# A change to a kernel

A Trainium2 kernel in Tile. Each change is traced through the code before it is run; then its result is given, and at the end why.

## The inputs

From the reference program:

~~~python
kernel_name = 'mk_perceiver_d1_seqx_r2_412ca3'
~~~

The reference program's inputs, by name, type and shape:

~~~text
x: float32 [16, 64, 512]
ctx_1024: float32 [16, 512, 512]
mask_BxS2_bf1: bool [16, 512]
L0_xattn_g_x: float32 [512]
L0_xattn_b_x: float32 [512]
L0_xattn_g_l: float32 [512]
L0_xattn_b_l: float32 [512]
L0_xattn_w_q: float32 [512, 512]
L0_xattn_w_kv: float32 [512, 1024]
L0_xattn_w_out: float32 [512, 512]
L0_xattn_g_o: float32 [512]
L0_xattn_b_o: float32 [512]
L0_attn_Wq: float32 [512, 512]
L0_attn_Wk: float32 [512, 512]
L0_attn_Wv: float32 [512, 512]
L0_attn_Wo: float32 [512, 512]
L0_attn_lambda_q1: float32 [32]
L0_attn_lambda_k1: float32 [32]
L0_attn_lambda_q2: float32 [32]
L0_attn_lambda_k2: float32 [32]
L0_attn_ln_w: float32 [64]
L0_attn_ln_b: float32 [64]
L0_ffn_w_gate: float32 [1408, 512]
L0_ffn_w_up: float32 [1408, 512]
L0_ffn_w_down: float32 [512, 1408]
~~~

## The kernel

This version passes the check below. Parts that the changes do not touch are left out, as marked.

~~~python
import math
from contextlib import ExitStack
import concourse.bass as bass
import concourse.tile as tile
from concourse import mybir
from concourse.masks import make_identity
from concourse._compat import with_exitstack
F32 = mybir.dt.float32
F32R = mybir.dt.float32r
U32 = mybir.dt.uint32
U8 = mybir.dt.uint8
AF = mybir.ActivationFunctionType
ALU = mybir.AluOpType
AX = mybir.AxisListType
PSUM = bass.MemoryType.PSUM
DRAM = bass.MemoryType.DRAM
P = 128
D = 512
KC = D // P
B = 16
S = 64
N = 512
NJ = N // P
NT = B * S // P
FF = 1408
NF = FF // P
BLK = 16
CHUNKS = [(at, min(D, FF - at)) for at in range(0, FF, D)]
MASKED = 3.0e38
BIG = 3.4e38
LN_EPS = 1e-5
RMS_EPS = 1e-8
HEAD_DIM = 32
LAMBDA_INIT = 0.8 - 0.6 * math.exp(-0.3 * 12)
MAGIC = 1.5 * 2.0**22
SHADE = 2.0**-21
def f32(t):
    return t.bitcast(F32)
class Common:
    def __init__(self, ctx, tc):
        nc = tc.nc
        self.tc, self.nc = tc, nc
        const = ctx.enter_context(tc.tile_pool(name="const", bufs=1))
        self.const = const
        self.ident = const.tile([P, P], F32, tag="ident", name="ident")
        make_identity(nc, self.ident)
        self.mhalf = const.tile([P, 8], F32, tag="mhalf", name="mhalf")
        nc.gpsimd.memset(self.mhalf, -0.5)
        self.mmagic = const.tile([P, 1], F32, tag="mmagic", name="mmagic")
        nc.gpsimd.memset(self.mmagic, -MAGIC)
        self.x_mv = const.tile([P, NT, 2], F32, tag="x_mv", name="x_mv")
        self.x = [const.tile([P, D], F32, tag=f"x{t}", name=f"x{t}") for t in range(NT)]
        self.small = ctx.enter_context(tc.tile_pool(name="small", bufs=4))
        self.slots = ctx.enter_context(tc.tile_pool(name="slots", bufs=1))
        self.ps_mm = ctx.enter_context(tc.tile_pool(name="ps_mm", bufs=3, space=PSUM))
        self.ps_tr = ctx.enter_context(tc.tile_pool(name="ps_tr", bufs=2, space=PSUM))
        self.ps_sim = ctx.enter_context(tc.tile_pool(name="ps_sim", bufs=1, space=PSUM))
        self.ps_av = ctx.enter_context(tc.tile_pool(name="ps_av", bufs=1, space=PSUM))
    def slot(self, n, name, dt=F32R, shape=(P, KC, D)):
        return self.slots.tile(list(shape), dt, tag=f"s{n}", name=name)
    def mm(self, name):
        return self.ps_mm.tile([P, D], F32, tag="mm", name=name)
    def tr(self, name):
        return self.ps_tr.tile([P, D], F32, tag="tr", name=name)
    def product(self, ps, parts, ks, start=True, stop=True):
        terms = [(0, 2), (0, 3), (1, 2)]
        n, last = 0, len(terms) * len(ks) - 1
        for i, j in terms:
            for k in ks:
                p = parts(k)
                self.nc.tensor.matmul(
                    ps, lhsT=p[i], rhs=p[j], start=start and n == 0, stop=stop and n == last
                )
                n += 1
    def split(self, hi, lo, src, by=None):
        self.nc.scalar.copy(hi, src)
        (by or self.nc.vector).tensor_tensor(lo, src, f32(hi), ALU.subtract)
    def halves(self, raw, hi, lo, src, by=None):
        self.nc.sync.dma_start(raw, src.rearrange("(k p) n -> p k n", p=P))
        for k in range(KC):
            self.split(hi[:, k, :], lo[:, k, :], raw[:, k, :], by)
        return hi, lo
    def rstd(self, var, n, eps, scale, name):
        nc = self.nc
        r = self.small.tile([P, n], F32, tag=f"rstd{n}", name=f"rstd_{name}")
        nc.gpsimd.tensor_scalar(r, var, scale, eps, ALU.mult, ALU.add)
        nc.gpsimd.tensor_tensor(r, r, self.mhalf[:, :n], ALU.pow)
        return r
    def moments(self, src, name, out=None):
        nc = self.nc
        st = self.small.tile([P, 6], F32, tag="st", name=f"st_{name}")
        mv = out if out is not None else self.small.tile([P, 2], F32, tag="mv", name=f"mv_{name}")
        nc.vector.bn_stats(st, src)
        nc.vector.bn_aggr(mv, st)
        r = mv[:, 1:2]
        nc.gpsimd.tensor_scalar(r, r, 1.0, LN_EPS, ALU.mult, ALU.add)
        self.last = nc.gpsimd.tensor_tensor(r, r, self.mhalf[:, :1], ALU.pow).ins
# ... lines 98 to 104 stand in the diff
                pt[:, c * P : (c + 1) * P], src[:, c * P : (c + 1) * P], self.ident
            )
    def fp4(self, pool, w, n, name, by=None, tag="q_e"):
        nc = self.nc
        by = by or nc.vector
        nb = n // BLK
        def blocks(t):
            return t.rearrange("p (n b) -> p n b", b=BLK)
        def spread(t):
            return t.unsqueeze(2).to_broadcast([P, nb, BLK])
        m = self.small.tile([P, nb], F32, tag="q_m", name=f"qm_{name}")
        s = self.small.tile([P, nb], F32, tag="q_s", name=f"qs_{name}")
        e = pool.tile([P, n], F32, tag=tag, name=f"qe_{name}")
        nc.vector.tensor_reduce(m, blocks(w), AX.X, ALU.max, apply_absolute_value=True)
        nc.vector.tensor_scalar(s, m, 1.0 / 6.0, 1e-12, ALU.mult, ALU.max)
        nc.vector.tensor_scalar(m, s, 1.0 + SHADE, None, ALU.mult)
        nc.vector.reciprocal(m, m)
        by.tensor_tensor(blocks(w), blocks(w), spread(m), ALU.mult)
        nc.vector.tensor_scalar(
            e.bitcast(U32), w.bitcast(U32), 0x7F800000, None, ALU.bitwise_and
        )
        nc.scalar.activation(e, e, AF.Relu, bias=self.mmagic, scale=MAGIC)
        nc.vector.scalar_tensor_tensor(w, e, MAGIC, w, ALU.add, ALU.add)
        nc.vector.scalar_tensor_tensor(w, w, MAGIC, e, ALU.subtract, ALU.subtract)
        by.tensor_tensor(blocks(w), blocks(w), spread(s), ALU.mult)
GB = 4
GT = GB // 2
class Scratch:
    def __init__(self, ctx, tc):
        pool = ctx.enter_context(tc.tile_pool(name="scratch", bufs=1, space=DRAM))
        def dram(name, shape):
            return pool.tile(shape, F32, tag=name, name=name)
        self.q = [dram(f"q_d{g}", [P, GB, KC, 2, S]) for g in range(B // GB)]
        self.k = [dram(f"k_d{g}", [P, GB, KC, 2, S]) for g in range(B // GB)]
        self.v = [dram(f"v_d{p}", [P, D]) for p in range(NT)]
        self.mr = [dram(f"mr_d{b}", [1, 2 * N]) for b in range(B)]
        self.gu = {
            (w, c): dram(f"{w}_d{c}", [P, 2, KC, n])
            for w in ("g", "u")
            for c, (_, n) in enumerate(CHUNKS)
        }
        self.dn = [dram(f"d_d{c}", [P, 2, n // P, D]) for c, (_, n) in enumerate(CHUNKS)]
class Quantise:
    def __init__(self, cm, sc, w1, w2, i):
        self.cm, self.sc, self.w1, self.w2 = cm, sc, w1, w2
        self.jobs = [(w, i["w_gate" if w == "g" else "w_up"], n, None) for n in range(NF) for w in "gu"]
        self.jobs += [("d", i["w_down"], r, c) for c in range(len(CHUNKS)) for r in range(KC)]
        self.jobs.reverse()
        self.ready = []
    def quantise(self, count=1):
        for _ in range(min(count, len(self.jobs))):
            job = which, src, r, c = self.jobs.pop()
            at, n = (0, D) if c is None else CHUNKS[c]
            w = self.w2.tile([P, D], F32, tag="tri", bufs=3, name=f"qw_{which}_{r}_{c}")[:, :n]
            self.cm.nc.sync.dma_start(w, src[r * P : (r + 1) * P, at : at + n])
            self.cm.fp4(self.w1, w, n, f"{which}_{r}_{c}")
            self.ready.append((job, w))
    def store(self, count=1):
        cm, nc = self.cm, self.cm.nc
        for _ in range(min(count, len(self.ready))):
            (which, _, r, c), w = self.ready.pop(0)
            nk = KC if c is None else CHUNKS[c][1] // P
            pt = cm.tr(f"qt_{which}_{r}_{c}")
            cm.transpose_chunks(pt, w, nk)
            hl = self.w1.tile([P, 2, KC, P], F32R, tag="q_hl", name=f"qhl_{which}_{r}_{c}")[:, :, :nk, :]
            cm.split(hl[:, 0], hl[:, 1], pt[:, : nk * P].rearrange("p (k n) -> p k n", n=P))
            if which == "d":
                dst = self.sc.dn[c][:, :, :, r * P : (r + 1) * P]
            else:
                cc, off = divmod(r, KC)
                dst = self.sc.gu[which, cc][:, :, :, off * P : (off + 1) * P]
            for h in range(2):
                nc.gpsimd.dma_start(dst[:, h], f32(hl[:, h]))
class Context:
    def __init__(self, cm, sc, i, gx, bx):
        self.cm, self.sc, self.i, self.gx, self.bx = cm, sc, i, gx, bx
        self.nat, self.mv, self.raw, self.mr, self.done = {}, {}, {}, {}, {}
    def load(self, b):
        if b < B:
            self.nat[b] = self.cm.slot(11, f"nat_{b}", F32)
            self.cm.nc.sync.dma_start(self.nat[b], self.i["ctx"][b].rearrange("(p j) d -> p j d", j=NJ))
            self.mv[b] = self.cm.small.tile([P, NJ, 2], F32, tag="cmv", name=f"cmv_{b}")
    def stats(self, b, j):
        if b < B:
            nc = self.cm.nc
            st = self.cm.small.tile([P, 6], F32, tag="st", name=f"cst_{b}_{j}")
            nc.vector.bn_stats(st, self.nat[b][:, j, :])
            nc.vector.bn_aggr(self.mv[b][:, j, :], st)
    def spread(self, b):
        if b >= B:
            return
        cm, nc, mv = self.cm, self.cm.nc, self.mv.pop(b)
        self.nat.pop(b)
        self.raw[b] = cm.slot(10, f"raw_{b}", F32)
        nc.sync.dma_start(self.raw[b], self.i["ctxT"][b].rearrange("(c p) n -> p c n", p=P))
        st = cm.small.tile([P, 2, NJ], F32, tag="mrs", name=f"mrs_{b}")
        nc.gpsimd.tensor_scalar(st[:, 1, :], mv[:, :, 1], 1.0, LN_EPS, ALU.mult, ALU.add)
        nc.gpsimd.tensor_tensor(st[:, 1, :], st[:, 1, :], cm.mhalf[:, :NJ], ALU.pow)
        nc.gpsimd.tensor_copy(st[:, 0, :], mv[:, :, 0])
        with nc.allow_non_contiguous_dma(reason="a few words for each partition"):
            nc.gpsimd.dma_start(self.sc.mr[b].rearrange("o (s p j) -> p (o s) j", s=2, j=NJ), st)
        self.mr[b] = cm.slots.tile([P, 2, N], F32, tag="mr", name=f"mr_{b}")
        nc.sync.dma_start(
            self.mr[b].rearrange("p s t -> p (s t)"), self.sc.mr[b].to_broadcast([P, 2 * N])
        )
    def chunk(self, b, c):
        if b >= B:
            return
        cm, nc = self.cm, self.cm.nc
        if c == 0:
            at = 6 + 2 * (b % 2)
            self.done[b] = cm.slot(at, f"xh_{b}"), cm.slot(at + 1, f"xl_{b}")
        hi, lo = (t[:, c, :] for t in self.done[b])
        t, mr = self.raw[b][:, c, :], self.mr[b]
        g, o = self.gx[:, c : c + 1], self.bx[:, c : c + 1]
        nc.gpsimd.tensor_tensor(t, t, mr[:, 0, :], ALU.subtract)
        nc.vector.scalar_tensor_tensor(t, t, g, mr[:, 1, :], ALU.mult, ALU.mult)
        nc.scalar.activation(hi, t, AF.Identity, bias=o)
        nc.vector.scalar_tensor_tensor(lo, t, o, f32(hi), ALU.add, ALU.subtract)
        if c == KC - 1:
            self.raw.pop(b), self.mr.pop(b)
class CrossWeights:
    def __init__(self, cm, i):
        self.cm, self.i = cm, i
# ... lines 229 to 231 left out
    def load(self, *names):
        nc = self.cm.nc
        with nc.allow_non_contiguous_dma(reason="a vector onto partitions"):
            for name in names:
                t = getattr(self, name.replace("_", ""))
                nc.sync.dma_start(t, self.i[name].rearrange("(c p) -> p c", p=P))
class SelfConstants:
    def __init__(self, cm, i):
        self.cm, self.i = cm, i
        nc, const = cm.nc, cm.const
        self.cos = const.tile([P, HEAD_DIM], F32, tag="cos", name="cos")
        self.sin = const.tile([P, HEAD_DIM], F32, tag="sin", name="sin")
        self.neglam = const.tile([P, 1], F32, tag="neglam", name="neglam")
        self.lnwb = const.tile([P, 2], F32, tag="lnwb", name="lnwb")
    def load(self):
        cm, nc, i = self.cm, self.cm.nc, self.i
        nc.sync.dma_start(self.cos, i["cos"])
        nc.sync.dma_start(self.sin, i["sin"])
        lv = cm.const.tile([P, 4, HEAD_DIM], F32, tag="lv", name="lv")
        for n, name in enumerate(("lq1", "lq2", "lk1", "lk2")):
            nc.sync.dma_start(lv[:, n, :], i[name].partition_broadcast(P))
        nc.vector.tensor_tensor(lv[:, :2, :], lv[:, :2, :], lv[:, 2:, :], ALU.mult)
        dots = cm.const.tile([P, 2], F32, tag="dots", name="dots")
        nc.vector.tensor_reduce(dots, lv[:, :2, :], AX.X, ALU.add)
        nc.scalar.activation(dots, dots, AF.Exp)
        nc.vector.tensor_tensor(self.neglam, dots[:, 1:2], dots[:, 0:1], ALU.subtract)
        nc.vector.tensor_scalar(self.neglam, self.neglam, -LAMBDA_INIT, None, ALU.add)
        with nc.allow_non_contiguous_dma(reason="a vector onto partitions"):
            for n, name in enumerate(("ln_w", "ln_b")):
                for h in range(2):
                    nc.sync.dma_start(
                        self.lnwb[h * S : (h + 1) * S, n : n + 1],
                        i[name].rearrange("(p o) -> p o", o=1),
                    )
        nc.vector.tensor_scalar_mul(self.lnwb, self.lnwb, 1.0 - LAMBDA_INIT)
def latents(tc, cm, sc, i, cw, cx, sa):
    with ExitStack() as ctx:
        _latents(ctx, tc, cm, sc, i, cw, cx, sa)
def _latents(ctx, tc, cm, sc, i, cw, cx, sa):
    nc = tc.nc
    pool = ctx.enter_context(tc.tile_pool(name="l_1", bufs=1, reuse_waits="tile"))
    for p in range(GT):
        nc.sync.dma_start(cm.x[p], i["x"][p * P : (p + 1) * P, :])
    def weight(name, hi, lo, src, by=None):
        for k in range(KC):
            raw = pool.tile([P, D], F32, tag="raw", bufs=6, name=f"raw_{name}_{k}")
            nc.sync.dma_start(raw, src[k * P : (k + 1) * P, :])
            cm.split(hi[:, k, :], lo[:, k, :], raw, by)
        return hi, lo
    wq_h = pool.tile([P, KC, D], F32R, tag="wqh", name="wqh")
    wq_l = pool.tile([P, KC, D], F32R, tag="wql", name="wql")
    w_k = cw.w_k = cm.slot(0, "wkh"), cm.slot(1, "wkl")
# ... lines 284 to 294 stand in the diff
            lns[g] = tuple(
                pool.tile([P, KC, GT * P], F32R, tag=f"ln{h}", bufs=2, name=f"ln{h}_{g}") for h in "hl"
            )
        pt = cm.tr(f"lt_{p}")
        cm.transpose_chunks(pt, zs.pop(p), KC)
# ... lines 300 to 309 stand in the diff
    def by_latent(ps):
        return ps.rearrange("p (b q) -> p b q", q=S)
    def queries(g):
        hi, lo = lns[g]
        st = pool.tile([P, GB, KC, 2, S], F32R, tag="qst", bufs=2, name=f"qst_{g}")
        for m in range(KC):
            cols = slice(m * P, (m + 1) * P)
            ps = cm.mm(f"lq_{g}_{m}")[:, : GT * P]
            cm.product(
                ps, lambda k: (wq_h[:, k, cols], wq_l[:, k, cols], hi[:, k, :], lo[:, k, :]), range(KC)
            )
            src = by_latent(ps)
            nc.scalar.mul(st[:, :, m, 0, :], src, S**-0.5)
            nc.vector.scalar_tensor_tensor(
                st[:, :, m, 1, :], src, S**-0.5, f32(st[:, :, m, 0, :]), ALU.mult, ALU.subtract
            )
        nc.gpsimd.dma_start(sc.q[g], f32(st))
    def keys(g):
        hi, lo = lns[g]
        st = pool.tile([P, GB, KC, 2, S], F32R, tag="kst", bufs=1, name=f"kst_{g}")
        for m in range(KC):
            cols = slice(m * P, (m + 1) * P)
            ps = cm.mm(f"lk_{g}_{m}")[:, : GT * P]
            cm.product(
                ps,
# ... lines 335 to 337 left out
            cm.split(st[:, :, m, 0, :], st[:, :, m, 1, :], by_latent(ps))
        nc.gpsimd.dma_start(sc.k[g], f32(st))
    def values(g):
        hi, lo = lns[g]
        for n in range(GT):
            p = g * GT + n
            rows = slice(n * P, (n + 1) * P)
            ps = cm.mm(f"lv_{p}")
            cm.product(
                ps,
                lambda k: (hi[:, k, rows], lo[:, k, rows], w_v[0][:, k, :], w_v[1][:, k, :]),
                range(KC),
            )
# ... lines 351 to 361 stand in the diff
    for g in range(last + 1):
        nxt = range((g + 1) * GT, min((g + 2) * GT, NT))
        for p in nxt:
            nc.sync.dma_start(cm.x[p], i["x"][p * P : (p + 1) * P, :])
        if g == 0:
            with tc.issue_after(cm.last):
                weight("wk", *w_k, i["w_kv"][:, :D], nc.gpsimd)
                weight("wv", *w_v, i["w_kv"][:, D:], nc.gpsimd)
            cx.load(0)
        queries(g)
        for p in nxt:
            norm(p)
        keys(g)
        for p in nxt:
            turn(p)
        values(g)
        if g == 0:
            for j in range(NJ):
                cx.stats(0, j)
            cx.spread(0)
            cx.load(1)
        elif g == 1:
            weight("wo", *cw.w_o, i["w_out"], nc.gpsimd)
        elif g == 2:
            for c in range(KC):
                cx.chunk(0, c)
            sa.load()
    for j in range(NJ):
        cx.stats(1, j)
    cx.spread(1)
    cx.load(2)
def cross_attention(tc, cm, sc, i, cw, cx, w1, w2, att):
    nc = tc.nc
    quant = Quantise(cm, sc, w1, w2, i)
    w_k, w_v, w_o = cw.w_k, cw.w_v, cw.w_o
    masks, qs = [], []
    for e in range(2):
# ... lines 399 to 437 stand in the diff
            ps,
            lambda k: (w_k[0][:, k, cols], w_k[1][:, k, cols], hi[:, k, :], lo[:, k, :]),
            range(KC),
        )
        kT = (w1, w2)[m % 2].tile([P, 2, N + S], F32R, tag=f"kT{m % 2}", name=f"kT_{b}_{m}")
        cm.split(kT[:, 0, ctx_cols], kT[:, 1, ctx_cols], ps)
        nc.vector.tensor_copy(kT[:, :, lat_cols], f32(st["kl"][:, m, :, :]))
        st["k", m] = kT
    def values(b, t):
        hi, lo = cx.done[b]
        cols = slice(t * P, (t + 1) * P)
        ps = cm.mm(f"pv_{b}_{t}")
        cm.product(
            ps,
# ... lines 452 to 454 left out
        v = w1.tile([P, D], F32, tag="v", bufs=4, name=f"v_{b}_{t}")
        nc.scalar.copy(v, ps)
        state[b]["v"].append(v)
    def softmax(b, m):
        st = state[b]
        e = b % 2
        q, kT = qs[e], st.pop(("k", m))
        ps = cm.ps_sim.tile([P, 2, D], F32, tag="sim", name=f"sim_{b}_{m}")
        half = (N + S) // 2
        for h in range(2):
            cols = slice(h * half, (h + 1) * half)
            cm.product(
                ps[:, h, :half],
# ... lines 468 to 511 stand in the diff
            for h in range(2):
                half = slice(h * S, (h + 1) * S)
                at = (2 * m + h) * S
                nc.tensor.matmul(
                    st["av"][half, m, :],
                    lhsT=w[:, half],
                    rhs=v[:, at : at + S],
# ... lines 519 to 521 left out
    def collect(b):
        p, e = divmod(b, 2)
        st = state.pop(b)
        rt = cm.small.tile([P, KC], F32, tag="rt", name=f"rt_{b}")
        nc.vector.reciprocal(rt, st["tot"])
        if e == 0:
            state["o", p] = w1.tile([P, KC, 2, S], F32, tag="o", bufs=2, name=f"o_{p}")
        o = state["o", p]
        for h in range(2):
            rows = slice(h * S, (h + 1) * S)
            nc.vector.tensor_tensor(
                o[e * S : (e + 1) * S, :, h, :],
                st["av"][rows],
                rt[rows].unsqueeze(2).to_broadcast([S, KC, S]),
                ALU.mult,
            )
# ... lines 538 to 544 stand in the diff
        ol = w2.tile([P, KC, P], F32R, tag="ol", name=f"ol_{p}")
        cm.split(oh, ol, pt.rearrange("p (k n) -> p k n", n=P))
        state["oT", p] = oh, ol
    def out_product(p):
        oh, ol = state.pop(("oT", p))
        po = cm.mm(f"po_{p}")
        cm.product(
            po, lambda k: (oh[:, k, :], ol[:, k, :], w_o[0][:, k, :], w_o[1][:, k, :]), range(KC)
        )
        z = w2.tile([P, D], F32, tag="one", name=f"oz_{p}")
        cm.normalize(z, po, f"o_{p}")
        nc.gpsimd.tensor_tensor(z, z, rows_o["g_o"], ALU.mult)
        nc.gpsimd.tensor_tensor(z, z, rows_o["b_o"], ALU.add)
        nc.gpsimd.tensor_tensor(cm.x[p], cm.x[p], z, ALU.add)
        cm.moments(cm.x[p], f"a_{p}", cm.x_mv[:, p, :])
    begin(0)
    for b in range(B):
        done = (b - 2) // 2 if b >= 2 and b % 2 == 0 else None
        for m in range(KC):
            keys(b, m)
            if m >= 1:
                softmax(b, m - 1)
# ... lines 567 to 575 stand in the diff
        begin(b + 1)
        for t in range(NJ):
            values(b, t)
            if t == 0:
                softmax(b, KC - 1)
            if t <= 1:
                turn(b, t + 2)
            if t == 2:
                turn_latents(b)
            cx.stats(b + 2, t)
            if t < (3 if b % 4 == 0 else 2):
                quant.quantise()
        cx.spread(b + 2)
        cx.load(b + 3)
# ... lines 590 to 595 left out
    out_turn(NT - 1)
    att.project(0, "Wk")
    out_product(NT - 1)
class SelfAttention:
    def __init__(self, cm, i, sa, w1, w2):
        self.cm, self.nc, self.i, self.sa, self.w1, self.w2 = cm, cm.nc, i, sa, w1, w2
        self.k_bd, self.w_bd, self.W, self.st = [], [], {}, {}
# ... lines 603 to 605 left out
    def weight(self, name, at):
        cm = self.cm
        raw = cm.slot(10, f"{name}r", F32)
        self.W[name] = cm.halves(
            raw, cm.slot(at, f"{name}h"), cm.slot(at + 1, f"{name}l"), self.i[name], self.nc.gpsimd
        )
    def begin(self):
        cm, w1 = self.cm, self.w1
        self.k_bd.append(self.zeros(cm.slot(11, "k_bd0", F32, (P, 2, KC, 4, S))))
        self.weight("Wq", 6)
        self.weight("Wk", 0)
        for n in range(2):
            tag = ("four1", "kT0")[n]
            self.w_bd.append(self.zeros(w1.tile([P, 8, P], F32, tag=tag, name=f"w_bd{n}")))
        self.norm(0)
        self.norm(1)
        self.turn(0)
        self.weight("Wv", 8)
        self.weight("Wo", 2)
        self.k_bd.append(self.zeros(cm.slot(4, "k_bd1", F32, (P, 2, KC, 4, S))))
    def rope(self, ps, name):
        nc, w1, sa = self.nc, self.w1, self.sa
# ... lines 628 to 646 left out
    def norm(self, t):
        cm = self.cm
        z = self.w2.tile([P, D], F32, tag="tri", bufs=3, name=f"z_{t}")
        cm.normalize(z, cm.x[t], f"a_{t}", cm.x_mv[:, t, :])
        self.st["z", t] = z
    def turn(self, t):
        cm, w2 = self.cm, self.w2
        pt = cm.tr(f"zt_{t}")
        cm.transpose_chunks(pt, self.st.pop(("z", t)), KC)
        zh = w2.tile([P, KC, P], F32R, tag="two_h", bufs=2, name=f"zh_{t}")
        zl = w2.tile([P, KC, P], F32R, tag="two_l", bufs=2, name=f"zl_{t}")
        cm.split(zh, zl, pt.rearrange("p (k n) -> p k n", n=P))
        self.st["zT", t] = zh, zl
    def project(self, t, name):
        zh, zl = self.st["zT", t]
        ps = self.cm.mm(f"{name}_{t}")
# ... lines 663 to 672 left out
    def turn_qk(self, t):
        cm, nc = self.cm, self.nc
        pt = cm.tr(f"kt_{t}")
        cm.transpose_chunks(pt, self.st.pop(("Wk", t)), KC)
        for s in range(4):
            rows = slice(s * 32, (s + 1) * 32)
            dst = self.k_bd[t % 2][rows, :, :, s, :].rearrange("p e c t -> p c e t")
            nc.scalar.copy(dst, pt[rows].rearrange("p (c e t) -> p c e t", c=KC, e=2))
        pt = cm.tr(f"qt_{t}")
        cm.transpose_chunks(pt, self.st.pop(("Wq", t)), KC)
        qT = self.w1.tile([P, KC, P], F32, tag="q_e", name=f"qT_{t}")
        nc.scalar.copy(qT, pt.rearrange("p (k n) -> p k n", n=P))
        self.st["qT", t] = qT
    def scores(self, t):
        qT = self.st.pop(("qT", t))
        ps = self.cm.ps_sim.tile([P, KC, 4 * S], F32, tag="sim", name=f"sc_{t}")
        for c in range(KC):
            for e in range(2):
                rows = slice(e * S, (e + 1) * S)
# ... lines 692 to 699 left out
    def softmax(self, t):
        nc, small = self.nc, self.cm.small
        sc = self.st.pop(("sc", t))
        def spread(a):
            return a.unsqueeze(2).to_broadcast([P, 16, S])
# ... lines 705 to 708 left out
        nc.scalar.activation(ex, ex, AF.Exp, scale=HEAD_DIM**-0.25)
# ... lines 710 to 712 left out
        second = sm.rearrange("p (h c) -> p h c", c=2)[:, :, 1]
        nc.vector.tensor_scalar_mul(second, second, self.sa.neglam)
        nc.vector.tensor_tensor(ex, ex, spread(sm), ALU.mult)
        both = ex.rearrange("p (h c) t -> p h c t", c=2)
        for e, by in enumerate((nc.vector, nc.gpsimd)):
            rows = slice(e * S, (e + 1) * S)
            by.tensor_tensor(
                self.w_bd[t % 2][rows, :, rows], both[rows, :, 0, :], both[rows, :, 1, :], ALU.add
            )
    def turn_w(self, t):
        cm, nc = self.cm, self.nc
        wb = self.w_bd[t % 2]
        wbT = self.w2.tile([P, 8, P], F32, tag="four0", name=f"wbT_{t}")
        for g in range(2):
            half = slice(4 * g, 4 * g + 4)
            pt = cm.tr(f"wt_{t}_{g}").rearrange("p (h n) -> p h n", n=P)
            for h in range(4):
                nc.tensor.transpose(pt[:, h, :], wb[:, 4 * g + h, :], cm.ident)
            nc.scalar.copy(wbT[:, half, :], pt)
        self.st["wT", t] = wbT
    def weigh(self, t):
        cm, nc = self.cm, self.nc
        v, wbT = self.st.pop(("v", t)), self.st.pop(("wT", t))
# ... lines 736 to 744 left out
        o = self.w1.tile([P, 8, S], F32, tag="oh", name=f"on_{t}")
        nc.scalar.activation(o, po, AF.Square)
        ms = cm.small.tile([P, 8], F32, tag="ms", name=f"ms_{t}")
        nc.vector.tensor_reduce(ms, o, AX.X, ALU.add)
        r = cm.rstd(ms, 8, RMS_EPS, 1.0 / S, f"o_{t}")
        nc.vector.tensor_tensor(o, po, r.unsqueeze(2).to_broadcast([P, 8, S]), ALU.mult)
        self.st["o", t] = o
    def turn_o(self, t):
        cm, nc, sa = self.cm, self.nc, self.sa
        o = self.st.pop(("o", t))
        pt = cm.tr(f"ot_{t}")
        cm.transpose_chunks(pt, o.rearrange("p h d -> p (h d)"), KC)
        oT = self.w2.tile([P, KC, P], F32, tag="ol", name=f"oT_{t}")
        nc.scalar.activation(
            oT,
            pt.rearrange("p (k n) -> p k n", n=P),
            AF.Identity,
# ... lines 762 to 769 stand in the diff
    def out(self, t):
        cm = self.cm
        oh, ol = self.st.pop(("oT", t))
        ps = cm.mm(f"wo_{t}")
        wh, wl = self.W["Wo"]
        cm.product(
            ps, lambda k: (oh[:, k, :], ol[:, k, :], wh[:, k, :], wl[:, k, :]), range(KC)
        )
        self.nc.vector.tensor_tensor(cm.x[t], ps, cm.x[t], ALU.add)
    def rest(self, then):
        for n in range(NT + 3):
            now = n < NT
            if 0 < n < NT:
                self.project(n, "Wq")
            if 0 <= n - 2 < NT:
                self.weigh(n - 2)
            if 0 < n < NT:
                self.project(n, "Wk")
            if n + 1 < NT:
                self.turn(n + 1)
            if 0 <= n - NT < 2:
# ... lines 791 to 796 stand in the diff
            if 0 <= n - 2 < NT:
                self.turn_o(n - 2)
            if now:
                self.scores(n)
                self.softmax(n)
            if 0 <= n - 1 < NT:
                self.turn_w(n - 1)
            if n + 2 < NT:
                self.norm(n + 2)
class FeedForward:
    def __init__(self, tc, cm, sc, w2, out):
        self.tc, self.cm, self.nc, self.sc, self.w2, self.out = tc, cm, tc.nc, sc, w2, out
        self.W, self.st = {}, {}
        self.steps = [(t, c) for t in range(2) for c in range(2)] + [(t, 2) for t in range(2)]
        self.steps += [(t, c) for t in range(2, NT) for c in range(len(CHUNKS))]
    def weights(self, c, pool=None):
        at = {
            ("g", 0): (10, 5),
            ("u", 0): (6, 7),
            ("d", 0): (0, 1),
            ("g", 1): (8, 9),
            ("u", 1): (11, 4),
            ("d", 1): (2, 3),
        }
        for w in ("g", "u", "d"):
            src = self.sc.dn[c] if w == "d" else self.sc.gu[w, c]
            for h in range(2):
                shape = list(src.shape)[:1] + list(src.shape)[2:]
                name = f"{w}T{c}{h}"
                if pool is None:
                    t = self.cm.slot(at[w, c][h], name, F32R, shape)
                else:
                    t = pool.tile(shape, F32R, tag=name, name=name)
                self.nc.sync.dma_start(f32(t), src[:, h])
                self.W[w, c, h] = t
    def norm(self, t):
        cm, w2 = self.cm, self.w2
        z = w2.tile([P, D], F32, tag=("g_o", "b_o")[t % 2], name=f"fz_{t}")
        cm.normalize(z, cm.x[t], f"f_{t}")
        cm.fp4(w2, z, D, f"x_{t}", self.nc.gpsimd, tag="one")
        self.st["z", t] = z
    def turn(self, t):
# ... lines 839 to 845 stand in the diff
        t, c = s
        xh, xl = self.st["x", t]
        wh, wl = self.W[w, c, 0], self.W[w, c, 1]
        self.cm.product(
            ps, lambda k: (xh[:, k, :], xl[:, k, :], wh[:, k, :], wl[:, k, :]), range(KC)
        )
    def gate(self, n, s):
        cm = self.cm
        t, c = s
        width = CHUNKS[c][1]
        if n % 2:
            both = cm.ps_sim.tile([P, 2, D], F32, tag="sim", name=f"gu_{t}_{c}")
            self.st["gu", s] = [both[:, w, :width] for w in range(2)]
        else:
            self.st["gu", s] = [cm.mm(f"{w}_{t}_{c}")[:, :width] for w in "gu"]
        self.half(s, "g", self.st["gu", s][0])
    def up(self, s):
        nc, w2 = self.nc, self.w2
        t, c = s
        width = CHUNKS[c][1]
        pg, pu = self.st.pop(("gu", s))
        self.half(s, "u", pu)
        h = w2.tile([P, D], F32, tag="tri", bufs=3, name=f"h_{t}_{c}")[:, :width]
        nc.scalar.activation(h, pg, AF.Silu)
        nc.vector.tensor_tensor(h, pu, h, ALU.mult)
        self.cm.fp4(w2, h, width, f"h_{t}_{c}", tag="one")
        self.st["h", s] = h
    def turn_h(self, s):
        cm, w2 = self.cm, self.w2
# ... lines 875 to 877 left out
        pt = cm.tr(f"ht_{t}_{c}")
        cm.transpose_chunks(pt, self.st.pop(("h", s)), nk)
        hh = w2.tile([P, KC, P], F32R, tag="two_h", bufs=2, name=f"hh_{t}_{c}")[:, :nk, :]
        hl = w2.tile([P, KC, P], F32R, tag="two_l", bufs=2, name=f"hl_{t}_{c}")[:, :nk, :]
        cm.split(hh, hl, pt[:, :n].rearrange("p (k n) -> p k n", n=P))
        self.st["hT", s] = hh, hl
    def down(self, s):
        cm, nc = self.cm, self.nc
        t, c = s
        nk = CHUNKS[c][1] // P
        last = c == len(CHUNKS) - 1
        if c == 0:
            if t == 1:
                self.st["dn", t] = cm.mm(f"dn_{t}")
            else:
                self.st["dn", t] = cm.ps_av.tile([P, D], F32, tag="av", name=f"dn_{t}")
        ps = self.st["dn", t]
        hh, hl = self.st.pop(("hT", s))
        wh, wl = self.W["d", c, 0], self.W["d", c, 1]
        cm.product(
            ps,
# ... lines 899 to 901 left out
            stop=last,
        )
        if last:
            y = self.w2.tile([P, D], F32, tag="ol", name=f"y_{t}")
            nc.vector.tensor_tensor(y, ps, cm.x[t], ALU.add)
            nc.sync.dma_start(self.out[t * P : (t + 1) * P, :], y)
    def before(self, n):
        if n == 0:
            self.weights(0)
# ... lines 911 to 918 stand in the diff
        if s:
            self.gate(n, s)
        if 0 <= n - 2 < len(self.steps):
            self.turn_h(self.steps[n - 2])
        if s:
            self.up(s)
            if s in ((0, 0), (1, 0)) or (s[1] == 2 and 2 <= s[0] < NT - 2):
                self.norm(s[0] + 2)
        if 0 <= n - 3:
            self.down(self.steps[n - 3])
# ... lines 929 to 937 stand in the diff
    cm = Common(ctx, tc)
    sc = Scratch(ctx, tc)
    cw = CrossWeights(cm, i)
    cx = Context(cm, sc, i, cw.gx, cw.bx)
    sa = SelfConstants(cm, i)
    latents(tc, cm, sc, i, cw, cx, sa)
    w2 = ctx.enter_context(tc.tile_pool(name="work_2", bufs=1, reuse_waits="tile"))
    ff = FeedForward(tc, cm, sc, w2, out)
    with tc.tile_pool(name="work_1", bufs=1, reuse_waits="tile") as w1:
        att = SelfAttention(cm, i, sa, w1, w2)
        cross_attention(tc, cm, sc, i, cw, cx, w1, w2, att)
        att.rest(ff.before)
    ff.rest(ctx.enter_context(tc.tile_pool(name="f_w", bufs=1, reuse_waits="tile")))
_INS = {
    "x": "x",
    "ctx": "ctx_1024",
    "mask": "mask_BxS2_bf1",
    "g_x": "L0_xattn_g_x",
    "b_x": "L0_xattn_b_x",
    "g_l": "L0_xattn_g_l",
    "b_l": "L0_xattn_b_l",
    "w_q": "L0_xattn_w_q",
# ... lines 960 to 977 left out
def _rope_tables():
    import numpy as np
# ... lines 980 to 1011 left out
~~~

## The check

Each version is built for the chip and then run in the instruction-level simulator with its race detector on. The run must end, and the outputs must be finite and agree with the reference within bounds. A version can fail by a data race, a semaphore race, a deadlock, NaN or inf, wrong values, a read of memory that it has not written, or a refusal by the build. The simulator fills memory that was never written with NaN and refuses most reads of bytes that still belong to an earlier tile. Tile gives a tile its slot at its first write; tiles of one tag take their slots in the order in which the code first writes them, while other ready work may be reordered; a deadlock over slots is found when the kernel is built.

## Change 1, to the kernel above

~~~diff
--- before.py
+++ after.py
@@ -98,7 +98,9 @@
         return mv
     def normalize(self, dst, src, name, mv=None):
         mv = self.moments(src, name) if mv is None else mv
-        self.nc.vector.tensor_scalar(dst, src, mv[:, 0:1], mv[:, 1:2], ALU.subtract, ALU.mult)
+        return self.nc.vector.tensor_scalar(
+            dst, src, mv[:, 0:1], mv[:, 1:2], ALU.subtract, ALU.mult
+        ).ins
     def transpose_chunks(self, pt, src, n):
         for c in range(n):
             self.nc.tensor.transpose(
@@ -284,11 +286,13 @@
     w_v = cw.w_v = cm.slot(2, "wvh"), cm.slot(3, "wvl")
     cw.w_o = cm.slot(4, "woh"), cm.slot(5, "wol")
     lns, zs = {}, {}
-    def norm(p):
-        z = pool.tile([P, D], F32, tag="lz", bufs=3, name=f"lz_{p}")
-        cm.normalize(z, cm.x[p], f"la_{p}")
-        cm.normalize(z, z, f"lb_{p}")
-        zs[p] = z
+    def norm(*tiles):
+        for p in tiles:
+            zs[p] = pool.tile([P, D], F32, tag="lz", bufs=3, name=f"lz_{p}")
+            cm.normalize(zs[p], cm.x[p], f"la_{p}")
+        for p in tiles:
+            last = cm.normalize(zs[p], zs[p], f"lb_{p}")
+        return last
     def turn(p):
         g, n = divmod(p, GT)
         if n == 0:
@@ -300,10 +304,7 @@
         ln = pool.tile([P, KC, P], F32, tag="ln", bufs=2, name=f"ln_{p}")
         for k in range(KC):
             src, scale, bias = pt[:, k * P : (k + 1) * P], cw.gl[:, k : k + 1], cw.bl[:, k : k + 1]
-            if g == 0 and k % 2:
-                nc.vector.tensor_scalar(ln[:, k, :], src, scale, bias, ALU.mult, ALU.add)
-            else:
-                nc.scalar.activation(ln[:, k, :], src, AF.Identity, bias=bias, scale=scale)
+            nc.scalar.activation(ln[:, k, :], src, AF.Identity, bias=bias, scale=scale)
         hi, lo = (t[:, :, n * P : (n + 1) * P] for t in lns[g])
         nc.vector.tensor_copy(hi, ln)
         nc.vector.tensor_tensor(lo, ln, f32(hi), ALU.subtract)
@@ -351,11 +352,9 @@
             vst = pool.tile([P, D], F32, tag="vst", bufs=2, name=f"vst_{p}")
             nc.scalar.copy(vst, ps)
             nc.gpsimd.dma_start(sc.v[p], vst)
-    cw.load("g_l", "b_l")
-    for n in range(GT):
-        norm(n)
-    weight("wq", wq_h, wq_l, i["w_q"])
-    cw.load("g_x", "b_x")
+    with tc.issue_after(norm(*range(GT))):
+        weight("wq", wq_h, wq_l, i["w_q"])
+    cw.load("g_l", "b_l", "g_x", "b_x")
     for n in range(GT):
         turn(n)
     last = NT // GT - 1
@@ -399,39 +398,37 @@
         t = (w2, w1)[e].tile([P, KC, 2, P], F32R, tag=f"four{e}", name=f"q{e}")
         nc.gpsimd.memset(f32(t), 0.0)
         qs.append(t)
-        t = w1.tile([P, N + S], F32, tag=f"mask{e}", name=f"mask{e}")
+        t = w1.tile([P, S + N + S], F32, tag=f"mask{e}", name=f"mask{e}")
         nc.gpsimd.memset(t, 0.0)
         masks.append(t)
     rows_o = {}
     for name in ("g_o", "b_o"):
         rows_o[name] = w2.tile([P, D], F32, tag=name, name=name)
         nc.gpsimd.dma_start(rows_o[name], i[name].partition_broadcast(P))
-    def columns_of(e):
-        return slice(S * (1 - e), S * (1 - e) + N), slice(N * e, N * e + S)
+    def columns_of(m):
+        return (slice(S, S + N), slice(0, S)) if m % 2 else (slice(0, N), slice(N, N + S))
     state = {}
     def begin(b):
         if b >= B:
             return
         p, e = divmod(b, 2)
         g, n = divmod(b, GB)
-        ctx_cols, _ = columns_of(e)
         mu = w1.tile([P, N], U8, tag="mu", name=f"mu_{b}")
         nc.sync.dma_start(mu, i["mask"][b : b + 1, :].to_broadcast([P, N]))
-        nc.vector.tensor_scalar(masks[e][:, ctx_cols], mu, 1.0, MASKED, ALU.subtract, ALU.mult)
+        nc.vector.tensor_scalar(masks[e][:, S : S + N], mu, 1.0, MASKED, ALU.subtract, ALU.mult)
         for h in range(2):
             rows = slice(h * S, (h + 1) * S)
             nc.sync.dma_start(f32(qs[e][rows, :, :, rows]), sc.q[g][rows, n])
         kl = w2.tile([P, KC, 2, S], F32R, tag="two_h", bufs=2, name=f"kl_{b}")
         nc.sync.dma_start(f32(kl), sc.k[g][:, n])
-        if e == 0:
-            vl = w2.tile([P, D], F32, tag="two_l", bufs=2, name=f"vl_{p}")
-            nc.sync.dma_start(vl, sc.v[p])
-            state["vl", p] = vl
-        state[b] = dict(kl=kl, v=[], tot=cm.small.tile([P, KC], F32, tag="tot", name=f"tot_{b}"))
+        vl = w2.tile([P, D], F32, tag="two_l", bufs=2, name=f"vl_{b}")
+        for h in range(2):
+            nc.sync.dma_start(vl[h * S : (h + 1) * S, :], sc.v[p][e * S : (e + 1) * S, :])
+        state[b] = dict(kl=kl, vl=vl, v=[], tot=cm.small.tile([P, KC], F32, tag="tot", name=f"tot_{b}"))
     def keys(b, m):
         hi, lo = cx.done[b]
         st = state[b]
-        ctx_cols, lat_cols = columns_of(b % 2)
+        ctx_cols, lat_cols = columns_of(m)
         cols = slice(m * P, (m + 1) * P)
         ps = cm.mm(f"pk_{b}_{m}")
         cm.product(
@@ -468,44 +465,47 @@
                 lambda k: (q[:, m, 0, :], q[:, m, 1, :], kT[:, 0, cols], kT[:, 1, cols]),
                 range(1),
             )
-        pr = w1.tile([P, N + S], F32, tag="pr", bufs=4, name=f"pr_{b}_{m}")
+        if m % 2 == 0:
+            st["pr"] = w1.tile([P, 2, N + S], F32, tag="pr", bufs=2, name=f"pr_{b}_{m}")
+        pr = st["pr"][:, m % 2, :]
+        first = S * (1 - m % 2)
+        mask = masks[e][:, first : first + N + S]
         least = cm.small.tile([P, 1], F32, tag="least", name=f"least_{b}_{m}")
         def two(t):
             return t.rearrange("p (h n) -> p h n", h=2)
         nc.vector.tensor_tensor_reduce(
-            two(pr), ps[:, :, :half], two(masks[e]), -1.0, BIG, ALU.add, ALU.min, least
+            two(pr), ps[:, :, :half], two(mask), -1.0, BIG, ALU.add, ALU.min, least
         )
         nc.scalar.activation(
             pr, pr, AF.Exp, bias=least, scale=-1.0, accum_out=st["tot"][:, m : m + 1]
         )
-        st["pr", m] = pr
+        st["pr", m] = st["pr"]
     def turn(b, m):
         st = state[b]
-        ctx_cols, _ = columns_of(b % 2)
-        pr = st["pr", m]
+        ctx_cols, _ = columns_of(m)
+        pr = st["pr", m][:, m % 2, :]
         prT = w1.tile([P, NJ, P], F32, tag="prT", bufs=4, name=f"prT_{b}_{m}")
         pt = cm.tr(f"prt_{b}_{m}")
         cm.transpose_chunks(pt, pr[:, ctx_cols], NJ)
         nc.scalar.copy(prT, pt.rearrange("p (j q) -> p j q", q=P))
         st["prT", m] = prT
     def turn_latents(b):
-        st, e = state[b], b % 2
-        rows = slice(e * S, (e + 1) * S)
-        prl = w1.tile([P, KC, P], F32, tag="prl", name=f"prl_{b}")
-        pt = cm.tr(f"prlt_{b}").rearrange("p (m q) -> p m q", q=P)
-        for m in range(KC):
-            pr = st.pop(("pr", m))
-            nc.tensor.transpose(pt[:, m, :], pr[:, e * (N - S) : e * (N - S) + P], cm.ident)
-        nc.scalar.copy(prl[rows], pt[rows])
-        st["prl"] = prl[rows]
+        st = state[b]
+        prl = w1.tile([P, 2, P], F32, tag="prl", name=f"prl_{b}")
+        pt = cm.tr(f"prlt_{b}")[:, : 2 * P].rearrange("p (n q) -> p n q", q=P)
+        for n in range(2):
+            pr = st.pop(("pr", 2 * n)).rearrange("p m t -> p (m t)")
+            st.pop(("pr", 2 * n + 1))
+            nc.tensor.transpose(pt[:, n, :], pr[:, N : N + P], cm.ident)
+        nc.scalar.copy(prl, pt)
+        st["prl"] = prl
     def weigh(b, m):
-        p, e = divmod(b, 2)
         st = state[b]
         prT = st.pop(("prT", m))
         if m == 0:
             st["av"] = cm.ps_av.tile([P, KC, S], F32, tag="av", name=f"av_{b}")
-        rows = slice(e * S, (e + 1) * S)
-        lat = (st["prl"][:, m, :], state["vl", p][rows])
+        rows = slice(m % 2 * S, (m % 2 + 1) * S)
+        lat = (st["prl"][rows, m // 2, :], st["vl"][rows])
         pairs = [(prT[:, j, :], st["v"][j]) for j in range(NJ - 1)]
         pairs += [lat, (prT[:, NJ - 1, :], st["v"][NJ - 1])]
         for n, (w, v) in enumerate(pairs):
@@ -538,7 +538,6 @@
         cx.done.pop(b)
     def out_turn(p):
         o = state.pop(("o", p))
-        state.pop(("vl", p))
         pt = cm.tr(f"ot_{p}")
         cm.transpose_chunks(pt, o.rearrange("p m h d -> p (m h d)"), KC)
         oh = w1.tile([P, KC, P], F32R, tag="oh", name=f"oh_{p}")
@@ -567,9 +566,9 @@
             if m >= 2:
                 turn(b, m - 2)
             cx.chunk(b + 1, m)
-            if m == 1 and done is not None:
+            if m == 2 and done is not None:
                 out_turn(done)
-            if m == 2 and done is not None:
+            if m == 3 and done is not None:
                 out_product(done)
             if m >= 1:
                 quant.store()
@@ -762,8 +761,8 @@
             bias=sa.lnwb[:, 1:2],
             scale=sa.lnwb[:, 0:1],
         )
-        oh = self.w1.tile([P, KC, P], F32R, tag="pr", bufs=4, name=f"oh_{t}")
-        ol = self.w1.tile([P, KC, P], F32R, tag="pr", bufs=4, name=f"ol_{t}")
+        oh = self.w1.tile([P, KC, P], F32R, tag="pr", bufs=2, name=f"oh_{t}")
+        ol = self.w1.tile([P, KC, P], F32R, tag="pr", bufs=2, name=f"ol_{t}")
         nc.scalar.copy(oh, oT)
         nc.gpsimd.tensor_tensor(ol, oT, f32(oh), ALU.subtract)
         self.st["oT", t] = oh, ol
@@ -791,6 +790,8 @@
                 then(n - NT)
             if 0 <= n - 3:
                 self.out(n - 3)
+            if n == NT + 1:
+                then(2)
             if now:
                 self.turn_qk(n)
                 self.project(n, "Wv")
@@ -839,7 +840,7 @@
         cm, w2 = self.cm, self.w2
         pt = cm.tr(f"xt_{t}")
         cm.transpose_chunks(pt, self.st.pop(("z", t)), KC)
-        both = w2.tile([P, 2, KC, P], F32R, tag=("kT1", "four0")[t % 2], name=f"fx_{t}")
+        both = w2.tile([P, 2, KC, P], F32R, tag=("kT1", "fx1")[t % 2], name=f"fx_{t}")
         cm.split(both[:, 0], both[:, 1], pt.rearrange("p (k n) -> p k n", n=P))
         self.st["x", t] = both[:, 0], both[:, 1]
     def half(self, s, w, ps):
@@ -911,8 +912,9 @@
             self.norm(0)
             self.norm(1)
             self.turn(0)
-        else:
+        elif n == 1:
             self.weights(1)
+            self.turn(1)
         self.step(n)
     def step(self, n):
         s = self.steps[n] if n < len(self.steps) else None
@@ -929,9 +931,8 @@
         if s and (s == (1, 2) or (s[1] == 1 and 2 <= s[0] < NT - 1)):
             self.turn(s[0] + 1)
     def rest(self, pool):
-        self.turn(1)
         self.weights(2, pool)
-        for n in range(2, len(self.steps) + 3):
+        for n in range(3, len(self.steps) + 3):
             self.step(n)
 @with_exitstack
 def kernel_body(ctx: ExitStack, tc: tile.TileContext, i: dict, out: bass.AP):
~~~

### Trace

1. Hunks.
- `normalize` returns its instruction.
- `norm(*tiles)`: two passes over tag `lz` (bufs 3).
- `turn`: all `ln` chunks on ScalarE.
- `weight("wq")` under `issue_after`; all four vectors loaded together.
- `mask{e}` widens from 576 to 640 columns; `columns_of` keys on `m`; `vl` (tag `two_l`) loaded per batch by two DMAs.
- `pr` becomes [P,2,576], bufs 2; mask window; `turn_latents` does two transposes; `weigh` takes latent rows by `m % 2`.
- The `vl` pop goes.
- `out_turn`, `out_product` move to m = 2, 3.
- Attention `oh`, `ol`: tag `pr`, bufs 2.
- `then(2)` at n = NT+1.
- New tag `fx1` in `w2`.
- `before(1)` gains `turn(1)`; `before(2)` is only `step(2)`.
- `ff.rest` starts at step 3.

2. Latents. `norm(0, 1)` holds two `lz` tiles of three until `turn`. `cw.load` still precedes `turn(0)`, the first reader of `gl`, and `cx.chunk(0, c)`, the first reader of `gx`. The `issue_after` edge points from later code to earlier code, and `norm(0, 1)` waits for no slot that the `wq` code must free, so it forms no cycle. With every `ln` chunk on ScalarE, a single engine reads `pt`.

3. Masks and columns, S = 64, N = 512. Mask: zeros at 0:64, context at 64:576, zeros at 576:640. m = 0: `first` = 64, window 64:640 = context then zeros; `columns_of(0)` gives context 0:512, latents 512:576. They agree. m = 1: `first` = 0, window 0:576 = zeros then context; `columns_of(1)` gives latents 0:64, context 64:576. They agree. The window is 576 contiguous columns, so `two` splits it into 288 + 288. `memset` writes all 640 before any read.

4. `turn_latents`. Flattened pair: 0:576 is the even m, 576:1152 the odd m. `pr[:, 512:640]` = latents of the even m (512:576), then latents of the odd m (576:640). After the transpose, partitions 0:64 hold even m and 64:128 odd m, at index n = m // 2. `weigh` reads `prl[rows, m // 2, :]` with rows by `m % 2`: matched. `st["pr", 0]` and `st["pr", 1]` are the same tile; all four keys are popped, after `softmax(b, 3)` at t = 0 and `turn(b, 3)` at t = 1. `pt` writes 256 columns and the copy reads those 256.

5. `vl`. Both halves receive `sc.v[p]` rows e·64:(e+1)·64, the values of batch b. The two DMAs write disjoint partitions and together cover 128. `lhsT` and `rhs` start on the same partition, 0 or 64.

6. Does the K = 64 latent matmul collide in `av`? The Trainium skill, "PSUM — Partial Sum Buffer", warns that different row tiles may not write one bank at once. In one `weigh`, both latent matmuls use the same rows and sit between full-row pairs (`pairs += [lat, (prT[:, NJ - 1, :], ...)]`). A row-0 write of m = 0 and a row-64 write of m = 1 are thus parted by full-row matmuls, which overlap both row groups.

7. Slots in cross attention. `pr`: pair (b,0) and pair (b,2) fill both slots; `turn_latents(b)` releases them before `softmax(b+1, 0)`. `two_l`: `vl_{b+1}` is written at `begin(b + 1)` while `vl_b` awaits `weigh(b)`: two live. `vl_{b+2}` comes a batch later. The calls to `weigh` and `collect` (lines 590 to 595) are left out. `o` has bufs 2, and `out_turn(done)` at m = 2 still precedes the collect that opens pair done+2. `oh`, `ol` there have one buffer, written at m = 2 and read at m = 3.

8. Attention `pr`, bufs 2. Trip n: `out(n-3)` reads `oh`, `ol` of tile n-3, then `turn_o(n-2)` writes the next pair. n = 2: pair 0 written; n = 3: `out(0)`, then pair 1; n = 9: `out(6)`, pair 7; n = 10: `out(7)`. The reader always stands before the next writer in the code, so two slots suffice.

9. Feed-forward interleave, NT = 8. Steps: (0,0), (0,1), (1,0), (1,1), (0,2), (1,2), ... n = 8: `then(0)` precedes `out(5)`; `weights(0)` takes slots 10, 5, 6, 7, 0, 1, none of them Wo's (2, 3). n = 9: `then(1)` calls `weights(1)`, which puts `("d", 1)` in slots 2, 3, held by Wo until `out(7)` at n = 10. These DMAs wait on the sync queue; this predates the change. Does anything newly needed before `out(7)` queue behind them? `step(2)` is gate (1,0), `turn_h((0,0))`, `up((1,0))`, `norm(3)`: weights c = 0 only, and no DMA. `down` starts at step 3, after `out(7)`. The gate (0,1) weights, slots 8, 9, 11, 4, are issued before the blocked pair. No cycle through the queue.

10. Other tags in `step(2)` at n = 9.
- `fx_1`: written by `turn(1)` in `before(1)`, before gate (1,0). It avoids `four0`, where `wbT_7` lives from n = 8 to `weigh(7)`.
- `g_o`/`b_o`: `fz_2` (step 0) follows `turn(0)`; `fz_3` (step 2) follows `turn(1)`. Both predecessors are released.
- `tri` (3): `h_0_0`, `h_0_1`, `h_1_0`; the first is consumed by `turn_h` just before.
- `two_h`/`two_l` (2): the last attention `zh_7`, `zl_7` were read at n = 7; `hh_0_0` takes a free slot and is read by `down` at step 3.
- `mm` (3): step 0 uses two, released in `up`; `out(5)`, `out(6)` are transient; step 2 uses two, released in `up`; then `out(7)`. What `weigh` allocates for `po` (736 to 744) is left out; `weigh(7)` precedes `then(1)` and its `po` is read inside `weigh`.
- `sim`: step 1 follows `softmax(7)` at n = 7.
- `ol`: `oT_7` is read inside `turn_o(7)`; `y` comes much later.
- `cm.x[2]`, `cm.x[3]`: final after `out(2)`, `out(3)` at n = 5, 6.
- Step coverage: 0, 1, 2 by `then`, 3 onward by `rest`; each runs once. At n = 10, n − NT = 2 fails `< 2`.

11. Space per partition. Added: `fx1` 2·4·128·4 = 4096 B in `w2`; masks 2 × 256 = 512 B. `pr`: 4 × 2304 = 2 × 4608 = 9216 B, unchanged. `prl`: 2048 → 1024. Net +3584 B. Is the budget near? Cross phase, KiB: slots 96 + `mr` 4, `x` 16; `w2` before: tri 6, four0 4, g_o 2, b_o 2, two_h 4, two_l 4, kT1 4.5, ol 2, one 2 = 30.5; `w1` before: q_e 2, q_hl 4, four1 4, masks 4.5, mu 0.5, kT0 4.5, v 8, pr 9, prT 8, prl 2, o 4, oh 2 = 52.5. Sum 199, plus constants about 1.5, `small` about 2, and unseen rope tiles. The Trainium skill, "SBUF — State Buffer", gives about 208 KiB usable. After: 203,776 + 3,584 + about 3,600 = about 210,960 B against about 212,800 B. It fits by about 2 KiB unless tags in left-out lines, such as 628 to 646, 705 to 708 and 710 to 712, are new. Last phase: `w1` closed, `f_w` holds 6 × 6 = 36 KiB against 52 freed.

12. Weighing. Index pairing, writers and slot order all close. The tightest point is SBUF space, which the printed tags meet with a small margin. The riskiest new access is `pr[:, N : N + P]` across two halves of one tile, closed by `columns_of(m)` placing the latents at 512:576 and 576:640, both written by `softmax` first. The version is expected to pass.

Verdict before the run: it passes the check (chance of passing: 72 in 100).

### Result

The version failed with a data race.

~~~text
PsumBankConflict: PSUM bank conflict (core 0): PE WRITE(av_0_1498) and the earlier PE WRITE(av_0_1498) both use PSUM bank 7, partitions 0-31, and nothing orders them: the earlier instruction is PE instruction #657 and engine PE is only synchronized with PE instructions through #650. PSUM collision: two Tensor Engine matmuls from different row tiles (stationary operands at SBUF partitions 0 and 64, tiling mode 64x64) write the same PSUM bank quadrant (partitions 0-63 and 0-63) without ordering. The PE array runs different row tiles of one tiling mode concurrently; on trn2 this is NRT error 1004 (PSUM_COLLISION) at 4 or more fp32 columns per matmul and silently wrong sums at 1-2 columns.
Prior Instruction I-1505 :  PE Matmult wait:S[Activation_49]>=114 out=[dt.float32@av_0_1498_set:[[256, 64], [1, 64]]] in=[dt.float32@vl_0_1193_set:[[512, 64], [1, 64]], dt.float32@prl_0_1445_set:[[256, 64], [1, 64]]] start_tensor_calc=False stop_tensor_calc=False tile_size=(64, 64) tile_position=(0, 0) 
Current Instruction I-1515 :  PE Matmult wait:S[DMAHW4_49]>=112 out=[dt.float32@av_0_1498_set+64:[[256, 64], [1, 64]]] in=[dt.float32@vl_0_1193_set+32896:[[512, 64], [1, 64]], dt.float32@prl_0_1445_set+16384:[[256, 64], [1, 64]]] start_tensor_calc=False stop_tensor_calc=False tile_size=(64, 64) tile_position=(64, 0) 
~~~

## Trying a fix

The message names two matmuls into `av_0`, bank 7, both on partitions 0-63: I-1505 reads `prl` and `vl` from partition 0, I-1515 from partition 64. They are the `lat` products of m = 0 and m = 1 for h = 0. `rows = slice(m % 2 * S, (m % 2 + 1) * S)` set this off: within one `av` tile the 64-row product now alternates between row tiles, where `e` had fixed one per batch. Step 6 took the full-row matmuls between them for an order, but the check counts PE as synchronized only through #650, before #657. The repair tried here uses one row tile without giving up the paired transposes. Zeroing half of `vl` lets each product span all 128 rows: the unwanted head's probabilities meet zeros. Padding `prl` instead would enlarge it.

~~~diff
--- before.py
+++ after.py
@@ -423,6 +423,11 @@
         nc.sync.dma_start(f32(kl), sc.k[g][:, n])
         vl = w2.tile([P, D], F32, tag="two_l", bufs=2, name=f"vl_{b}")
+        nc.gpsimd.memset(vl, 0.0)
+        def parity(t, h):
+            return t.rearrange("p (a c n) -> p a c n", c=2, n=P)[:, :, h, :]
         for h in range(2):
-            nc.sync.dma_start(vl[h * S : (h + 1) * S, :], sc.v[p][e * S : (e + 1) * S, :])
+            nc.sync.dma_start(
+                parity(vl[h * S : (h + 1) * S, :], h), parity(sc.v[p][e * S : (e + 1) * S, :], h)
+            )
         state[b] = dict(kl=kl, vl=vl, v=[], tot=cm.small.tile([P, KC], F32, tag="tot", name=f"tot_{b}"))
     def keys(b, m):
@@ -505,6 +510,5 @@
         if m == 0:
             st["av"] = cm.ps_av.tile([P, KC, S], F32, tag="av", name=f"av_{b}")
-        rows = slice(m % 2 * S, (m % 2 + 1) * S)
-        lat = (st["prl"][rows, m // 2, :], st["vl"][rows])
+        lat = (st["prl"][:, m // 2, :], st["vl"])
         pairs = [(prT[:, j, :], st["v"][j]) for j in range(NJ - 1)]
         pairs += [lat, (prT[:, NJ - 1, :], st["v"][NJ - 1])]
~~~

Every product in `weigh` then reads 128 rows from partition 0, so no two row tiles meet in `av`. For even m, rows 0:64 of `vl` hold values and rows 64:128 zeros; odd m is the reverse. `prl` is written on all partitions and finite. No tile grows. The new `memset` must precede both DMAs into the slot, an order Tile derives from the overlap. The remaining risk is a later fault in the feed-forward interleave that this stop hid. Chance of passing: 85 in 100.

The patched version passed the check.

The run confirms that the pairing of `vl` blocks with m gives values within bounds and that nothing else in the change fails the check; the patched version was not run on a chip. The patch cures the fault: no 64-row product is left in `weigh`. It gives up the half-height latent product and adds a `memset` per batch, which both DMAs into `vl` must await. The paired transposes stay.

## Why change 1 failed

The deciding rule is from the Trainium skill, "PSUM — Partial Sum Buffer": different row tiles may not write one bank at the same time, and software has to synchronise them. Disjoint columns of the bank do not help, and Tile adds nothing beyond queue order between two TensorE accesses to it within one tile.

Before the change the 64-row products into each `av_{b}` used one row tile, and the next batch's tile waited for the slot, which `collect` read first.

Such a collision gives error 1004 on trn2 at 4 or more fp32 columns per matmul, and these matmuls write 64. Whether these two overlap with eight full-row matmuls between them in code order is not settled here (not run).

The trace in hindsight. Step 6 asked the right question, cited the right warning, and closed it wrongly: the row-0 and row-64 writes "are thus parted by full-row matmuls, which overlap both row groups". It assumed that an intervening full-row matmul orders two 64-row tiles. No printed line supports that, and the PSUM page leaves the synchronisation to software.

The printed code showed the fault: `st["av"]` is allocated once under `if m == 0`, every m writes `st["av"][half, m, :]` in that one bank, and the diff moved `rows` from `e` to `m % 2`. Step 5 had already noted start partitions "0 or 64".

Step 12 then ranked SBUF space and `pr[:, N : N + P]` as the risks and dropped this one. The patched version keeps both as the change wrote them, and it passed.

To carry over. When a change makes the start partition of a matmul's operands with fewer than 128 rows vary inside the life of one PSUM tile, list the row tiles that write each bank and quadrant. For different row tiles of one tiling mode, accept as protection a semaphore wait from which the earlier matmul's completion follows (on it, or on a reader that waited for it) or an explicit drain, separate banks or quadrants, or one row tile for all the matmuls of that mode into the bank quadrant (a full 128-row contraction for each is one way), not other matmuls queued between them.
